# A change to a kernel

A Trainium2 kernel in raw Bass. Each change is traced through the code before it is run; then its result is given, and at the end why.

## The inputs

From the reference program:

~~~python
kernel_name = 'mk_gps_d1_gnn_r32_1e6ff2'
~~~

The reference program's inputs, by name, type and shape:

~~~text
x: float32 [3125, 256]
src: int32 [53125]
dst: int32 [53125]
edge_attr_64: float32 [53125, 64]
L0_gnn_u: float32 [64, 128]
L0_gnn_W1: float32 [448, 512]
L0_gnn_b1: float32 [512]
L0_gnn_W2: float32 [512, 256]
L0_gnn_b2: float32 [256]
L0_mix_Wqkv: float32 [768, 256]
L0_mix_bqkv: float32 [768]
L0_mix_Wproj: float32 [256, 256]
L0_mix_bproj: float32 [256]
L0_mix_temperature: float32 [1, 8, 1, 1]
L0_ffn_router_w: float32 [8, 256]
L0_ffn_w1: float32 [8, 256, 256]
L0_ffn_b1: float32 [8, 256]
L0_ffn_w2: float32 [8, 256, 256]
L0_ffn_b2: float32 [8, 256]
~~~

## The kernel

This version passes the check below. Parts that the changes do not touch are left out, as marked.

~~~python
import concourse.bass as bass
from concourse import mybir
from contextlib import ExitStack
fp32 = mybir.dt.float32
bf16 = mybir.dt.bfloat16
i32 = mybir.dt.int32
u32 = mybir.dt.uint32
ALU = mybir.AluOpType
ACT = mybir.ActivationFunctionType
AX = mybir.AxisListType
def gps_layer(nc, x, src_col, src_row, edge_attr, u_in, W1, b1, W2, b2, WqkvT, bqkv, WprojT, bproj, temperature,
              routerT, ew1, eb1, ew2, eb2, out):
    N, C = x.shape
    P = 125
    T = N // P
    EA = edge_attr.shape[1]
    ET = src_col.shape[1]
    CH = 16
    NCH = ET // CH
    G4 = 4
    NGR = ET // G4
    TW = 80
# ... lines 23 to 29 stand in the diff
    KC = C // 128
    H = temperature.shape[0]
    D = C // H
    E = ew1.shape[0]
    OFF = 16
    QC = OFF * D // 128
    LF = 16 + D + 1
# ... lines 37 to 40 left out
    NS = 2 * N // 128 + E
# ... lines 42 to 53 left out
    with ctx:
        def sb(name, shape, dt=fp32):
            return ctx.enter_context(nc.sbuf_tensor(name, shape, dt))
        def sem(name):
            return ctx.enter_context(nc.semaphore(name))
# ... lines 59 to 62 left out
        x_res = sb("x_res", [P, T, C])
# ... lines 64 to 75 left out
        ones = sb("ones", [128, 128])
        ident = sb("ident", [128, 128])
        upper = sb("upper", [P, P])
        wqkv = sb("wqkv", [128, KC, 3 * C])
        w1x = sb("w1x", [128, KC, HID])
        w1u = sb("w1u", [128, HID])
        w1a = sb("w1a", [EA + 1, HID])
        w2s = sb("w2s", [128, MC, C])
        wproj = sb("wproj", [128, KC, C])
        wr = sb("wr", [128, KC, E])
        NBR = 4 + 2 * E
# ... lines 87 to 92 stand in the diff
        mask = sb("mask", [2 * LF, 2 * VE])
        sq_half = sb("sq_half", [128, 1])
        bias3 = sb("bias3", [3, NBR, C], bf16)
        ones3 = sb("ones3", [3, P], bf16)
        ones3w = sb("ones3w", [3, 128], bf16)
# ... lines 98 to 104 stand in the diff
        exp_i = sb("exp_i", [1, NS], i32)
        row_i = sb("row_i", [1, NS], i32)
        r1 = sb("r1", [128, 16500])
        r1_off = [0]
        def carve(shape, dt=fp32, parts=None, at=None):
            n = 1
            for s in shape[1:]:
                n *= s
            words = (n + 1) // 2 if dt == bf16 else n
            o = r1_off[0] if at is None else at
            if at is None:
                r1_off[0] += words
            assert o + words <= 16500, o + words
            v = r1[0:shape[0], o:o + words]
            if dt != fp32:
                v = v.bitcast(dt)
                if dt == bf16:
                    v = v[:, 0:n]
            if len(shape) == 3:
                v = v.rearrange("p (a b) -> p a b", a=shape[1])
            elif len(shape) == 4:
                v = v.rearrange("p (a b c) -> p a b c", a=shape[1], b=shape[2])
            elif len(shape) == 5:
                v = v.rearrange("p (a b c d) -> p a b c d", a=shape[1], b=shape[2], c=shape[3])
            return v
# ... lines 130 to 140 left out
        sqs = carve([P, 2, C])
        attn = carve([P, 2, C])
        r1_off[0] = max(first_only, r1_off[0])
        xT = carve([128, 2, KC, P])
        kdup = carve([P, 2, H, 2 * D])
        last = carve([P, 2, H, LF])
        mq = carve([128, H // 2, QC, 2 * VW])
        ml = carve([2 * LF, H // 2, 2 * VW])
        attnT = carve([128, 2, KC, P])
        ssq = carve([P, 2, H])
        nm = carve([P, 2, H])
# ... lines 152 to 157 stand in the diff
        hpre2 = carve([128, 2, MC * P])
        after_xl = r1_off[0]
        aggT = carve([EA + 1, T * P])
# ... lines 161 to 184 left out
        both = carve([P, T, E])
        top = carve([P, 2, T])
# ... lines 187 to 203 stand in the diff
        rank8 = sb("rank8", [P, E])
        NW = E * KC * C
# ... lines 206 to 208 left out
        bparts = r2t[0:NBR, T * C + 2 * C:T * C + 2 * C + 3 * C // 2].bitcast(bf16).rearrange("p (a c) -> p a c", a=3)
# ... lines 210 to 212 left out
        phi = r2t[0:P, 0:2 * H * OFF * D].rearrange("p (u h o d) -> p u h o d", u=2, h=H, o=OFF)
        ew1_s = r2t[:, 0:NW].rearrange("p (k n) -> p k n", k=KC)
        ew2_s = r2t[:, NW:2 * NW].rearrange("p (k n) -> p k n", k=KC)
        ps = ctx.enter_context(nc.psum_tensor("ps", [128, 8 * BANK], fp32))
        def bank(b, parts=128, a=0, z=BANK):
            return ps[0:parts, b * BANK + a:b * BANK + z]
        gate = sem("gate")
        src_loaded = sem("src_loaded")
        x_loaded = [sem(f"x_loaded{c}") for c in range(T // XC)]
        b_loaded = sem("b_loaded")
        wqkv_loaded = sem("wqkv_loaded")
        w_loaded = sem("w_loaded")
# ... lines 225 to 234 left out
        sums_ready = sem("sums_ready")
# ... lines 236 to 243 left out
        aggT_ready = sem("aggT_ready")
        agg_one = sem("agg_one")
        pool_step = sem("pool_step")
        bias_ready = sem("bias_ready")
        bias_spread = sem("bias_spread")
        brow_ps = sem("brow_ps")
        x_stats = sem("x_stats")
        mix_init = sem("mix_init")
        std_ready = sem("std_ready")
        rstd_ready = sem("rstd_ready")
# ... lines 254 to 257 left out
        kv_ps = sem("kv_ps")
# ... lines 259 to 275 left out
        q_ps = sem("q_ps")
        qsq_ready = sem("qsq_ready")
        qssq_ready = sem("qssq_ready")
        qinv_ready = sem("qinv_ready")
        qroot_ready = sem("qroot_ready")
        qdup_ready = sem("qdup_ready")
        qlin_ready = sem("qlin_ready")
        qphi_ready = [sem(f"qphi_ready{h}") for h in range(2)]
        qlast_ready = sem("qlast_ready")
        NJ = H + 2
        grp_ps = [sem(f"grp_ps{j}") for j in range(2)]
# ... lines 287 to 290 left out
        attn_ready = sem("attn_ready")
# ... lines 292 to 295 left out
        ew_loaded = sem("ew_loaded")
# ... lines 297 to 318 left out
        table_ready = sem("table_ready")
        routed_rows = [sem(f"routed_rows{c}") for c in range(3)]
        spare_filled = sem("spare_filled")
        xs_loaded = [sem(f"xs_loaded{h}") for h in range(SB)]
# ... lines 323 to 331 stand in the diff
        ys_stored = [sem(f"ys_stored{h}") for h in range(SB)]
        yb_loaded = [sem(f"yb_loaded{g}") for g in range(T // FT)]
# ... lines 334 to 336 left out
        PARTS = ((0, 112), (112, P))
        def wait(eng, s, n):
            if not (isinstance(n, int) and n <= 0):
                eng.wait_ge(s, n)
        def hold(eng, s, n):
            if isinstance(n, int):
                wait(eng, s, n)
            else:
                eng.wait_ge(s, n)
                eng.sem_inc(gate)
# ... lines 347 to 358 left out
        def before1(t):
            return PRE + (3 * min(t, T) + 1) // 2
        def before2(t):
            return before1(T) + min(NGR - before1(T), -(-(NGR - before1(T)) * min(t, T) // (T - 1)))
        def pass1_groups(t):
            return list(range(before1(t), before1(t + 1))) if t < T else []
        def pass2_groups(t):
            return list(range(before2(t), before2(t + 1))) if t < T else []
        def dedup_at(g):
            if g < PRE:
# ... lines 369 to 375 stand in the diff
                return at_[0:P, 0:2 * FT * C].rearrange("p (a t c) -> p a t c", a=2, t=FT)
            w = 2 * FT * C
            return r2t[0:P, (g - 2) * w:(g - 1) * w].rearrange("p (a t c) -> p a t c", a=2, t=FT)
        def step_at(st, d):
            s, h, nth = st
            return s + d, (h + d) % SB, nth + (h + d) // SB
# ... lines 382 to 387 left out
        def some(st):
            return not isinstance(st[0], int) or 0 <= st[0] < NS
        def inside(t):
            return not isinstance(t, int) or 0 <= t < T
# ... lines 392 to 397 left out
        def _(sp):
            def load_rows(c):
                wait(sp, same_ready, CH * (c - 1))
                sp.dma_start(srow[:, c % 2, :], src_row[c * CH:(c + 1) * CH, :].rearrange("c p -> (c p)")
                             .rearrange("(a n) -> a n", a=1).to_broadcast([128, CH * 128])).then_inc(srow_loaded[c % 2], 16)
            def load_edges(c):
                wait(sp, dedup_ps, CH // G4 * (c - 1))
                sp.dma_start(edges[:, c % 2, :, 0:EA], edge_attr.rearrange("(p j) f -> p j f", p=128)[:, c * CH:(c + 1) * CH, :]
                             ).then_inc(edges_loaded[c % 2], 16)
            sp.dma_start(src_i, src_col).then_inc(src_loaded, 16)
            load_rows(0)
            sp.wait_ge(edges_one, 1)
            load_edges(0)
# ... lines 411 to 424 stand in the diff
            sp.wait_ge(dedup_ps, NGR)
            for k in range(G4):
                sp.wait_ge(added[k], 16 * NGR)
                for a, z in PARTS:
                    sp.dma_start(table_sb(k)[a:z], tables[k][0:N, :].rearrange("(p t) f -> p t f", p=P)[a:z]).then_inc(tables_back[k], 16)
            hv = hpre_dram.rearrange("(t p) c -> t p c", p=128)
            def load_hpre(t, u, k):
                if not inside(t):
                    return
                wait(sp, hsum_ready, t - 1)
                sp.dma_start(hpre2[:, u, :], hv[bass.ds(t, 1), :, :].rearrange("a p c -> (a p) c")).then_inc(hpre_back[u], 16)
            sp.wait_ge(x1_ready, T)
            sp.wait_ge(hpre_stored[0], 16 * (T // 2 + 1))
            sp.wait_ge(hpre_stored[1], 16 * (T // 2))
# ... lines 439 to 475 left out
        def _(pool):
# ... lines 477 to 513 left out
            pool.affine_select(out=mask[:, 0:VE], in_=mask[:, 0:VE], compare_op=ALU.is_ge, fill=0.0, base=LF - 1,
                               pattern=[[0, VE]], channel_multiplier=-1).then_inc(consts, 1)
            pool.affine_select(out=mask[:, VE:2 * VE], in_=mask[:, VE:2 * VE], compare_op=ALU.is_ge, fill=0.0, base=-LF,
                               pattern=[[0, VE]], channel_multiplier=1).then_inc(consts, 1)
            def pool_link(ins):
                n[0] += 1
                ins.then_inc(pool_step, 1)
                pool.wait_ge(pool_step, n[0])
            pool_link(pool.memset(ones3[:, :], 1.0))
            pool_link(pool.memset(ones3w[:, :], 1.0))
            pool_link(pool.memset(vn[:, :, :, :], 0.0))
            pool.memset(vr[:, :, :, :], 0.0).then_inc(mix_init, 1)
            pool.memset(vn[:, :, :, D:VE], 1.0 / N).then_inc(mix_init, 1)
            pool.memset(last[:, :, :, LF - 1:LF], 1.0).then_inc(mix_init, 1)
            pool.sem_inc(mix_init)
            for g in range(NGR):
                if g % (CH // G4) == 0:
                    pool.wait_ge(addr_ready, g // (CH // G4) + 1)
                pool.wait_ge(sums_ready, g + 1)
                for k in range(G4):
# ... lines 534 to 537 left out
                    pool.indirect_dma_start(out=tables[k], out_offset=bass.IndirectOffsetOnAxis(ap=addr[:, j:j + 1], axis=0),
                                            in_=sums[:, j % OR, :], in_offset=None, compute_op=ALU.add).then_inc(added[k], 16)
            pool.wait_ge(x1_ready, T)
            pool.memset(aggT[EA:EA + 1, :], 1.0).then_inc(agg_one, 1)
# ... lines 542 to 559 left out
            def scatter_outputs(sts):
                for s, h, nth in filter(some, sts):
                    hold(pool, ys_ready, s + 1)
                    hold(pool, idx_ready, s + 1)
                    pool.indirect_dma_start(out=youts, out_offset=bass.IndirectOffsetOnAxis(ap=y_idx[:, h:h + 1], axis=0),
                                            in_=ys[:, h, :], in_offset=None, bounds_check=2 * N - 1, oob_is_err=False).then_inc(ys_stored[h], 16)
# ... lines 566 to 573 stand in the diff
            load(bias_rows[4 + E:4 + 2 * E, :], eb2, b_loaded)
# ... lines 575 to 594 stand in the diff
                wait(act, added[G4 - 1], 16 * (g - OR // G4 + 2))
                r0 = g % (OR // G4) * G4
                act.activation(sums[:, r0:r0 + G4, 0:F], bank(b, 128, c0, c0 + G4 * F).rearrange("p (k f) -> p k f", k=G4),
                               ACT.Copy).then_inc(sums_ready, 1)
            def x_sums(c):
                act.wait_ge(x_loaded[c], 32)
                for t in range(c * XC, (c + 1) * XC):
                    act.activation(x_dev[:, t % XC, :], x_res[:, t, :], ACT.Copy, accum_out=x_sum[:, t:t + 1]).then_inc(x_stats, 1)
                act.wait_ge(x_stats, c * (2 * XC + 2) + XC)
                here = slice(c * XC, (c + 1) * XC)
                act.activation(neg_mean[:, here], x_sum[:, here], ACT.Copy, scale=-1.0 / C).then_inc(x_stats, 1)
            def x_squares(c):
                here = slice(c * XC, (c + 1) * XC)
                act.wait_ge(x_stats, c * (2 * XC + 2) + XC + 1)
                for t in range(c * XC, (c + 1) * XC):
                    act.activation(x_dev[:, t % XC, :], x_res[:, t, :], ACT.Square, bias=neg_mean[:, t:t + 1],
                                   accum_out=rstd[:, t:t + 1]).then_inc(x_stats, 1)
                act.wait_ge(x_stats, c * (2 * XC + 2) + 2 * XC + 1)
                act.activation(rstd[:, here], rstd[:, here], ACT.Copy, scale=1.0 / C, bias=LN_EPS).then_inc(x_stats, 1)
# ... lines 614 to 624 stand in the diff
            def xT_copy(t, u):
                if not inside(t):
# ... lines 627 to 629 left out
                act.activation(xT[:, u, :, :], bank(0, 128, 0, KC * P).rearrange("p (k c) -> p k c", k=KC),
                               ACT.Copy).then_inc(xT_ready, 1)
            def pass1(t, u, k):
                if inside(t):
# ... lines 634 to 637 left out
                    act.activation(kdup[:, u, :, :].rearrange("p h (a d) -> p h a d", a=2),
                                   bank(1 + u, P, 0, C).rearrange("p (h d) -> p h d", h=H).unsqueeze(2)
                                   .to_broadcast([P, H, 2, D]), ACT.Copy).then_inc(kdup_ready, 1)
                    wait(act, m_added, t - 1)
                    act.activation(vn[:, u, :, 0:D], bank(1 + u, P, C, 2 * C).rearrange("p (h d) -> p h d", h=H),
                                   ACT.Copy, scale=1.0 / N).then_inc(vn_ready, 1)
                    act.activation(phi[:, u, :, 0, :], bank(1 + u, P, 0, C).rearrange("p (h d) -> p h d", h=H),
                                   ACT.Square).then_inc(ksq_ready, 1)
                    hold(act, xT_ready, t + 1)
                    act.activation(xT_all[:, :, bass.ds(t * P, P)], xT[:, u, :, :], ACT.Copy).then_inc(xT_kept, 1)
# ... lines 648 to 651 left out
                    act.activation(rr[:, u, :], r2[:, u, :], ACT.Sqrt).then_inc(rk_ready, 1)
# ... lines 653 to 660 left out
            def q_square(t, u):
                if not inside(t):
# ... lines 663 to 680 stand in the diff
                wait(act, attnT_ps, t + 1)
                act.activation(attnT[:, u, :, :], bank(7, 128, 0, KC * P).rearrange("p (k c) -> p k c", k=KC),
                               ACT.Copy).then_inc(attnT_ready, 1)
            def pass2(t, u, k):
                if inside(t):
                    for j in range(NJ):
                        rows = 2 * LF if j == H else 128
                        if j < NJ - 1:
                            wait(act, grp_ps[j % 2], split(t, j))
                            wait(act, y_added, t * (H // 2 + 1) + max(j // 2 - 1, 0))
                            act.activation(phT[0:rows, j // 2 % 2 * 2 + j % 2, :], bank(1 + j % 2, rows, 0, QC * P),
                                           ACT.Copy).then_inc(grp_ready[j % 2], 1)
                        else:
                            wait(act, grp_ps[j % 2], split(t, j))
                            wait(act, hpre_stored[u], k * 16)
# ... lines 696 to 717 stand in the diff
                act.wait_ge(aggT_ps, b + 1)
                act.activation(aggT[0:EA, b * BPB * P:b * BPB * P + nb], bank((0, 7, 5, 6)[b % 4], EA, 0, nb),
                               ACT.Copy).then_inc(aggT_ready, 1)
            def relu(t, u):
                if not inside(t):
# ... lines 723 to 749 left out
            def xsT_copy(st):
                if not some(st):
                    return
                s, h, nth = st
                wait(act, xs_ps, s + 1)
                wait(act, eh_ps, s - 1)
                act.activation(xsT[:, h % 2, :], bank(h % 2, 128, 0, C), ACT.Copy).then_inc(xsT_ready, 1)
            def gelu(st):
                if not some(st):
# ... lines 759 to 772 stand in the diff
                act.wait_ge(ys_stored[h], 16 * ((NS - h + SB - 1) // SB))
            act.wait_ge(ey_ps, NS)
            for g in range(T // FT):
                for a, z in PARTS:
                    act.dma_start(outputs_of(g)[a:z, 1, :, :], youts[N:2 * N, :]
                                 .rearrange("(p t) c -> p t c", p=P)[a:z, g * FT:(g + 1) * FT, :]).then_inc(yb_loaded[g], 16)
            for g in range(1, T // FT, 2):
                act.wait_ge(yb_added, g + 1)
                for a, z in PARTS:
                    act.dma_start(out.rearrange("(p t) c -> p t c", p=P)[a:z, g * FT:(g + 1) * FT, :],
                                 x_res[a:z, g * FT:(g + 1) * FT, :]).then_inc(stored, 16)
        @block.tensor
        def _(pe):
            mm = pe.matmul
            def dedup(g):
# ... lines 788 to 791 left out
                wait(pe, sums_ready, g - 1 if g < PRE else g)
# ... lines 793 to 798 left out
            for b in (3, 4, 5, 6, 7):
                mm(bank(b), lhsT=zeros[:, 0:128], rhs=zeros[:, 0:1].to_broadcast([128, BANK]), start=True, stop=False, skip_group_check=True)
            for g in range(PRE):
                dedup(g)
            pe.wait_ge(wqkv_loaded, 16)
            pe.wait_ge(bias_spread, 48)
            def xT_of(t, u):
                if not inside(t):
                    return
                wait(pe, xn_ready, t + 1)
                wait(pe, xT_ready, t)
                wait(pe, sums_ready, before1(t - 1) + 1 if t else PRE)
                for k in range(KC):
                    m = pe.transpose(bank(0, 128, k * P, (k + 1) * P), xn[:, u, k * 128:(k + 1) * 128], ident[0:P, 0:P])
                m.then_inc(xT_ps, 1)
            def project(dst, xt, c0, width):
                for k in range(KC):
                    mm(dst, lhsT=xt[:, k, :], rhs=wqkv[:, k, c0:c0 + width], start=(k == 0), stop=False)
                return mm(dst, lhsT=ones3[:, :], rhs=bias3[:, c0 // C:(c0 + width) // C, :].rearrange("p a c -> p (a c)"), start=False, stop=True)
# ... lines 818 to 836 left out
            def pass1(t, u, k):
                gs = pass1_groups(t)
                if inside(t):
# ... lines 840 to 843 left out
                    project(bank(1 + u, P), xT[:, u], C, 2 * C).then_inc(kv_ps, 1)
# ... lines 845 to 852 left out
            def queries(t, u):
# ... lines 854 to 862 stand in the diff
                pe.wait_ge(m_copied, g + 1)
                if g >= 2:
                    pe.wait_ge(mT_taken, g - 1)
                for c in range(QC):
# ... lines 867 to 873 stand in the diff
                    wait(pe, qphi_ready[0], t + 1)
                if j == H // 2:
                    wait(pe, qphi_ready[1], t + 1)
# ... lines 877 to 914 left out
            def y_T(t, u):
                if not inside(t):
# ... lines 917 to 922 stand in the diff
            def attn_T(t, u):
                if not inside(t):
                    return
                wait(pe, attn_ready, t + 1)
# ... lines 927 to 932 left out
            def proj(t, u):
# ... lines 934 to 936 left out
                dst = bank(7, P, 256, 256 + C)
                for k in range(KC):
                    mm(dst, lhsT=attnT[:, u, k, :], rhs=wproj[:, k, :], start=(k == 0), stop=False)
                mm(dst, lhsT=ones3[:, :], rhs=bias3[:, 3, :], start=False, stop=True).then_inc(proj_ps, 1)
            def pass2(t, u, k):
# ... lines 942 to 948 stand in the diff
                    queries(t + 2, u)
# ... lines 950 to 969 stand in the diff
                    y_T(t - 1, 1 - u)
# ... lines 971 to 1030 left out
            pe.wait_ge(table_ready, 1)
            pe.wait_ge(ew_loaded, 16 * 2 * KC)
            def xs_T(st):
                if not some(st):
                    return
                s, h, nth = st
                wait(pe, xs_loaded[h], nth * 16 + 16)
# ... lines 1038 to 1041 left out
            def layer(dst, xt, w, bias_row, col):
                for k in range(KC):
                    mm(dst, lhsT=xt[:, k * 128:(k + 1) * 128], rhs=w[:, k, bass.ds(col, C)], start=(k == 0), stop=False)
                return mm(dst, lhsT=ones3w[:, :], rhs=bias3[:, bias_row:bias_row + E, :].rearrange("p e c -> p (e c)")[:, bass.ds(col, C)],
# ... lines 1046 to 1067 stand in the diff
                s, h, nth = st
                wait(pe, hT_ready, s + 1)
                hold(pe, ys_ready, s - 1)
                layer(bank(6 + h % 2, 128, 0, C), hT[:, h % 2, :], ew2_s, 4 + E, col).then_inc(ey_ps, 1)
            def expert_steps(sts):
                cols = [expert_of(step_at(sts[0], -1)), expert_of(sts[0])]
# ... lines 1074 to 1085 stand in the diff
            n = [0]
            def link(ins):
                n[0] += 1
                ins.then_inc(dve_step, 1)
                v.wait_ge(dve_step, n[0])
# ... lines 1091 to 1097 left out
            def compare(g):
                if g >= NGR:
                    return
                c, h, _ = edge_sum(g * G4)
                v.wait_ge(srow_loaded[h], 16 * (c // 2 + 1))
                wait(v, dedup_ps, g - SR // G4 + 1)
                for j in range(g * G4, (g + 1) * G4):
                    v.scalar_tensor_tensor(same[:, j % SR, :], srow[:, h, j % CH * 128:(j % CH + 1) * 128], src_f[:, j:j + 1],
                                           below[:, :], ALU.is_equal, ALU.mult, accum_out=rank[:, j:j + 1]).then_inc(same_ready, 1)
                if (g + 1) * G4 % CH == 0:
                    here = slice(c * CH, (c + 1) * CH)
# ... lines 1109 to 1115 stand in the diff
            link(v.tensor_copy(bparts[:, 0, :], bias_rows[:, :]))
            link(v.tensor_tensor(brest[:, :], bias_rows[:, :], bparts[:, 0, :], ALU.subtract))
# ... lines 1118 to 1125 stand in the diff
                v.reciprocal(rstd[:, here], rstd[:, here]).then_inc(rstd_ready, 1)
            x_scales(0)
            def xn_of(t, u):
                if not inside(t):
                    return
                wait(v, xT_ps, t - 1)
                v.wait_ge(rstd_ready, t // XC + 1)
                v.tensor_scalar(xn[:, u, :], x_res[:, bass.ds(t, 1), :].rearrange("p a c -> p (a c)"),
                                neg_mean[:, bass.ds(t, 1)], rstd[:, bass.ds(t, 1)], ALU.add, ALU.mult).then_inc(xn_ready, 1)
            def heads(ap, w):
                return ap.rearrange("p (h d) -> p h d", h=H) if w is None else ap.unsqueeze(2).to_broadcast([P, H, w])
            def keys(t, u):
# ... lines 1138 to 1141 left out
                v.tensor_reduce(ssq[:, u, :], phi[:, u, :, 0, :], AX.X, ALU.add).then_inc(ssq_ready, 1)
# ... lines 1143 to 1168 left out
            def xr(t, u):
# ... lines 1170 to 1172 left out
                v.tensor_copy(xT[:, u, :, :], xT_all[:, :, bass.ds(t * P, P)]).then_inc(xr_ready, 1)
            def norm_a(t, u):
                if not inside(t):
                    return
                wait(v, qsq_ready, t + 1)
                v.tensor_reduce(ssq[:, u, :], heads(sqs[:, u, :], None), AX.X, ALU.add).then_inc(qssq_ready, 1)
                wait(v, qssq_ready, t + 1)
                link(v.tensor_scalar(nm[:, u, :], ssq[:, u, :], SC2, EPS2, ALU.mult, ALU.max))
                v.reciprocal(r2[:, u, :], nm[:, u, :]).then_inc(qinv_ready, 1)
# ... lines 1182 to 1201 stand in the diff
                    return
                wait(v, qlin_ready, t + 1)
                v.tensor_tensor(last[:, u, :, 0:16], last[:, u, :, 16:32], last[:, u, :, 32:48], ALU.mult).then_inc(qlast_ready, 1)
            def x1(t, u):
                if not inside(t):
                    return
                wait(v, proj_ps, t + 1)
                xv = x_res[:, bass.ds(t, 1), :].rearrange("p a c -> p (a c)")
                v.tensor_tensor(xv, bank(7, P, 256, 256 + C), xv, ALU.add).then_inc(x1_ready, 1)
# ... lines 1211 to 1216 left out
            def normalise(t, u):
# ... lines 1218 to 1223 left out
                v.tensor_tensor(heads(attn[:, u, :], None), yv[:, :, 0:D], heads(ry[:, u, :], D), ALU.mult).then_inc(attn_ready, 1)
            def pass2(t, u, k):
# ... lines 1226 to 1234 left out
                for g in pass2_groups(t):
                    compare(g + 2)
            v.wait_ge(kv_ps, T)
# ... lines 1238 to 1245 stand in the diff
            norm_a(0, 0)
            for g in range(H // 2):
                v.wait_ge(mT_ps, g + 1)
                v.tensor_scalar(mq[:, g, 0, :], bank(1 + g % 2, 128, 0, 128), sq_half[:, 0:1], None, ALU.mult)
# ... lines 1250 to 1253 left out
            v.tensor_tensor(ml.rearrange("p g (a e) -> p g a e", a=2)[:, :, :, 0:VE],
                            bank(3, 2 * LF, 0, H * VE).rearrange("p (g a e) -> p g a e", g=H // 2, a=2),
                            mask[:, :].rearrange("p (a e) -> p a e", a=2).unsqueeze(1).to_broadcast([2 * LF, H // 2, 2, VE]),
                            ALU.mult).then_inc(m_ready, 1)
# ... lines 1258 to 1389 left out
            choose(2)
            place(2)
# ... lines 1392 to 1417 stand in the diff
                s, h, nth = st
                wait(v, xs_loaded[h], nth * 16 + 16)
                wait(v, ys_stored[h], nth * 16)
                v.tensor_copy(y_idx[:, h:h + 1], xs[:, h, C + 1:XF]).then_inc(idx_ready, 1)
            def weigh(st):
                if not some(st):
                    return
                s, h, nth = st
                wait(v, ey_ps, s + 1)
                wait(v, ys_stored[h], nth * 16)
# ... lines 1428 to 1436 stand in the diff
                xv = x_res[:, g * FT:(g + 1) * FT, :]
                v.wait_ge(yb_loaded[g], 64)
                link(v.tensor_tensor(xv, xv, outputs_of(g)[:, 0, :, :], ALU.add))
                v.tensor_tensor(xv, xv, outputs_of(g)[:, 1, :, :], ALU.add).then_inc(yb_added, 1)
# ... lines 1441 to 1468 left out
~~~

## The check

Each version is built for the chip and then run in the instruction-level simulator with its race detector on. The run must end, and the outputs must be finite and agree with the reference within bounds. A version can fail by a data race, a semaphore race, a deadlock, NaN or inf, wrong values, a read of memory that it has not written, or a refusal by the build. The simulator fills memory that was never written with NaN and refuses most reads of bytes that still belong to an earlier tile.

## Change 1, to the kernel above

~~~diff
--- before.py
+++ after.py
@@ -23,7 +23,7 @@
     TROWS = 3328
     SR = 16
     OR = 32
-    PRE = 8
+    PRE = 4
     XC = 5
     HID = W1.shape[1]
     MC = HID // 128
@@ -87,6 +87,7 @@
         bias_rows = sb("bias_rows", [NBR, C])
         u0 = sb("u0", [128, 1])
         temp = sb("temp", [P, H])
+        temp2 = sb("temp2", [P, H])
         x_sum = sb("x_sum", [P, T])
         neg_mean = sb("neg_mean", [P, T])
         rstd = sb("rstd", [P, T])
@@ -98,7 +99,9 @@
         dst_row = sb("dst_row", [P, T])
         reg_start = sb("reg_start", [128, E])
         reg_part = sb("reg_part", [128, E])
-        step_row = sb("step_row", [1, NS])
+        step_row = sb("step_row", [128, NS])
+        b1_cols = sb("b1_cols", [128, KC, E])
+        step_bias = sb("step_bias", [128, KC, NS])
         pad_rows = sb("pad_rows", [128, XF])
         pad_idx = sb("pad_idx", [128, E], u32)
         row_idx = sb("row_idx", [P, 2, T], u32)
@@ -152,6 +155,7 @@
         r2 = carve([P, 2, H])
         rr = carve([P, 2, H])
         rq = carve([P, 2, H])
+        rq2 = carve([P, 2, H])
         ry = carve([P, 2, H])
         r1_off[0] = 0
         xl_all = carve([P, T, XF])
@@ -187,17 +191,17 @@
         red = carve([P, T])
         e_n = carve([128, E])
         e_i = carve([128, E], i32)
-        e_pad = carve([1, E])
-        e_end = carve([1, E])
-        past = carve([1, NS, E])
-        pasts = carve([1, NS, E])
-        exp_f = carve([1, NS])
-        row_f = carve([1, NS])
+        e_pad = carve([128, E])
+        e_end = carve([128, E])
+        past = carve([128, NS, E])
+        pasts = carve([128, NS, E])
+        exp_f = carve([128, NS])
+        row_f = carve([128, NS])
         r1_off[0] = after_xl
         xs = carve([128, SB, XF])
         xsT = carve([128, 2, C])
-        hg = carve([128, 2, C])
         hT = carve([128, 2, C])
+        w1_now = carve([128, 2, KC, C])
         ys = carve([128, SB, C])
         y_idx = carve([128, SB], u32)
         FT = 5
@@ -323,9 +327,8 @@
         xs_ps = sem("xs_ps")
         xsT_ready = sem("xsT_ready")
         eh_ps = sem("eh_ps")
-        hg_ready = sem("hg_ready")
-        hg_ps = sem("hg_ps")
         hT_ready = sem("hT_ready")
+        w1_copied = sem("w1_copied")
         ey_ps = sem("ey_ps")
         ys_ready = sem("ys_ready")
         idx_ready = sem("idx_ready")
@@ -369,7 +372,9 @@
                 return g % 2, 250
             if g < before1(T):
                 return 0, 250
-            return (6, 0)[next(t for t in range(T) if g < before2(t + 1)) % 2], 0
+            return 5, 0
+        def q_home(u):
+            return bank((0, 6)[u], P, 0, C)
         def outputs_of(g):
             if g < 2:
                 at_ = (srow[:, :, :].rearrange("p h c -> p (h c)").bitcast(fp32), sums[:, :, :].rearrange("p r f -> p (r f)"))[g]
@@ -411,14 +416,36 @@
             sp.wait_ge(zero_ready, 1)
             for k in range(G4):
                 sp.dma_start(tables[k].rearrange("(p r) f -> p (r f)", p=128), zero_rows).then_inc(tables_zeroed[k], 16)
-            for c in range(1, 3):
-                load_rows(c)
-                load_edges(c)
-                if c == 1:
-                    sp.wait_ge(bias_ready, 1)
-                    for m in range(3):
-                        sp.dma_start(bias3[m:m + 1, :, :], bparts[:, m, :]).then_inc(bias_spread, 16)
-            for c in range(3, NCH):
+            xv = x.rearrange("(p t) c -> p t c", p=P)
+            def load_x(c):
+                for a, z in PARTS:
+                    sp.dma_start(x_res[a:z, c * XC:(c + 1) * XC, :], xv[a:z, c * XC:(c + 1) * XC, :]).then_inc(x_loaded[c], 16)
+            def load_late(dst, s, slow=False):
+                sp.dma_start(dst, s, allow_slow_non_contiguous=slow).then_inc(w_loaded, 16)
+            load_rows(1)
+            load_edges(1)
+            sp.wait_ge(bias_ready, 1)
+            for m in range(3):
+                sp.dma_start(bias3[m:m + 1, :, :], bparts[:, m, :]).then_inc(bias_spread, 16)
+            load_x(1)
+            load_rows(2)
+            load_edges(2)
+            for c in range(2, T // XC):
+                load_x(c)
+            load_rows(3)
+            load_edges(3)
+            load_late(w1x[:, :, :], W1[0:C, :].rearrange("(k p) n -> p k n", p=128))
+            load_late(w1a[0:EA, :], W1[C:C + EA, :])
+            load_late(w1u[:, :], W1[C + EA:C + EA + 128, :])
+            load_late(w1a[EA:EA + 1, :], b1.rearrange("(a n) -> a n", a=1))
+            load_late(u0[:, :], u_in[0:1, :].rearrange("a p -> p a"), slow=True)
+            for k in range(KC):
+                load_late(b1_cols[:, k, :], eb1[:, k * 128:(k + 1) * 128].rearrange("e p -> p e"), slow=True)
+            load_late(temp[:, :], temperature.rearrange("(a n) -> a n", a=1).to_broadcast([P, H]))
+            load_late(wproj[:, :, :], WprojT.rearrange("(k p) n -> p k n", p=128))
+            load_late(w2s[:, :, :], W2.rearrange("(k p) n -> p k n", p=128))
+            load_late(wr[:, :, :], routerT.rearrange("(k p) n -> p k n", p=128))
+            for c in range(4, NCH):
                 load_rows(c)
                 load_edges(c)
             sp.wait_ge(same_ready, ET)
@@ -566,8 +593,8 @@
             steps(pool, scatter_outputs, SB, 0)
         @block.scalar
         def _(act):
-            def load(dst, s, done=w_loaded, slow=False):
-                act.dma_start(dst, s, allow_slow_non_contiguous=slow).then_inc(done, 16)
+            def load(dst, s, done):
+                act.dma_start(dst, s).then_inc(done, 16)
             load(bias_rows[0:3, :], bqkv.rearrange("(a n) -> a n", a=3), b_loaded)
             load(bias_rows[3:4, :], bproj.rearrange("(a n) -> a n", a=1), b_loaded)
             load(bias_rows[4:4 + E, :], eb1, b_loaded)
@@ -575,20 +602,9 @@
             act.wait_ge(bias_zeroed, 1)
             load(bias_more[3:4, :], b2.rearrange("(a n) -> a n", a=1), b_loaded)
             xv = x.rearrange("(p t) c -> p t c", p=P)
-            for c in range(T // XC):
-                for a, z in PARTS:
-                    load(x_res[a:z, c * XC:(c + 1) * XC, :], xv[a:z, c * XC:(c + 1) * XC, :], x_loaded[c])
-                if c == 0:
-                    load(wqkv[:, :, :], WqkvT.rearrange("(k p) n -> p k n", p=128), wqkv_loaded)
-            load(w1x[:, :, :], W1[0:C, :].rearrange("(k p) n -> p k n", p=128))
-            load(w1a[0:EA, :], W1[C:C + EA, :])
-            load(w1u[:, :], W1[C + EA:C + EA + 128, :])
-            load(w1a[EA:EA + 1, :], b1.rearrange("(a n) -> a n", a=1))
-            load(u0[:, :], u_in[0:1, :].rearrange("a p -> p a"), slow=True)
-            load(temp[:, :], temperature.rearrange("(a n) -> a n", a=1).to_broadcast([P, H]))
-            load(wproj[:, :, :], WprojT.rearrange("(k p) n -> p k n", p=128))
-            load(w2s[:, :, :], W2.rearrange("(k p) n -> p k n", p=128))
-            load(wr[:, :, :], routerT.rearrange("(k p) n -> p k n", p=128))
+            for a, z in PARTS:
+                load(x_res[a:z, 0:XC, :], xv[a:z, 0:XC, :], x_loaded[0])
+            load(wqkv[:, :, :], WqkvT.rearrange("(k p) n -> p k n", p=128), wqkv_loaded)
             def sums_copy(g):
                 b, c0 = dedup_at(g)
                 act.wait_ge(dedup_ps, g + 1)
@@ -614,11 +630,11 @@
                 act.wait_ge(x_stats, (c + 1) * (2 * XC + 2))
                 act.activation(rstd[:, here], rstd[:, here], ACT.Sqrt).then_inc(std_ready, 1)
             act.wait_ge(sums_zeroed, 1)
-            for g in range(4):
+            for g in range(2):
                 sums_copy(g)
             x_sums(0)
             x_squares(0)
-            for g in range(4, PRE):
+            for g in range(2, PRE):
                 sums_copy(g)
             for k in range(G4):
                 act.wait_ge(tables_zeroed[k], 16)
@@ -663,18 +679,12 @@
                     return
                 wait(act, q_ps, t + 1)
                 wait(act, qssq_ready, t - 1)
-                act.activation(sqs[:, u, :], bank((0, 6)[u], P, 0, C), ACT.Square).then_inc(qsq_ready, 1)
+                act.activation(sqs[:, u, :], q_home(u), ACT.Square).then_inc(qsq_ready, 1)
             def q_root(t, u):
                 if not inside(t):
                     return
                 wait(act, qinv_ready, t + 1)
                 act.activation(rr[:, u, :], r2[:, u, :], ACT.Sqrt).then_inc(qroot_ready, 1)
-            def q_rows(t, u):
-                if not inside(t):
-                    return
-                wait(act, qdup_ready, t + 1)
-                wait(act, grp_ps[0], (t - 2) * (NJ // 2) + (H // 2 + 1))
-                act.activation(last[:, u, :, 16:16 + D], kdup[:, u, :, 0:D], ACT.Copy).then_inc(qlin_ready, 1)
             def attn_copy(t, u):
                 if not inside(t):
                     return
@@ -696,22 +706,19 @@
                             act.activation(hpre[:, u, :], bank(1 + j % 2, 128, 0, MC * P), ACT.Copy).then_inc(grp_ready[j % 2], 1)
                             hold(act, grp_ready[j % 2], split(t, j))
                             act.dma_start(hpre_dram[bass.ds(t * 128, 128), :], hpre[:, u, :]).then_inc(hpre_stored[u], 16)
-                        if j in (3, 5, 7) and len(pass2_groups(t)) > (j - 3) // 2:
-                            sums_copy(pass2_groups(t)[(j - 3) // 2])
+                        for g in pass2_groups(t)[{5: 0, 7: 1, 8: 2}.get(j, NGR):][:1]:
+                            sums_copy(g)
                         if j == 2:
                             q_square(t + 2, u)
                         if j == 4:
                             q_root(t + 2, u)
                         if j == 5:
                             attn_copy(t - 1, 1 - u)
-                        if j == 7:
-                            q_rows(t + 2, u)
                 else:
                     attn_copy(t - 1, 1 - u)
             for t in range(2):
                 q_square(t, t)
                 q_root(t, t)
-                q_rows(t, t)
             tiles(pass2, 2)
             for b in range(NBK):
                 nb = min(BPB, T - b * BPB) * P
@@ -759,14 +766,18 @@
                     return
                 s, h, nth = st
                 wait(act, eh_ps, s + 1)
-                wait(act, hg_ps, s - 1)
-                act.activation(hg[:, h % 2, :], bank(2 + h % 2, 128, 0, C), ACT.Gelu).then_inc(hg_ready, 1)
+                wait(act, ey_ps, s - 1)
+                for k in range(KC):
+                    z = act.activation(hT[:, h % 2, k * 128:(k + 1) * 128], bank(2 + h % 2, 128, k * 128, (k + 1) * 128), ACT.Gelu,
+                                       bias=step_bias[:, k, bass.ds(s, 1)])
+                z.then_inc(hT_ready, 1)
             def expert_steps(sts):
                 for st in sts:
                     xsT_copy(step_at(st, 2))
                     gelu(step_at(st, 1))
             xsT_copy((0, 0, 0))
             xsT_copy((1, 1, 0))
+            act.wait_ge(table_ready, 1)
             gelu((0, 0, 0))
             steps(act, expert_steps, SB, 2)
             for h in range(SB):
@@ -854,9 +865,11 @@
                 if not inside(t):
                     return
                 wait(pe, xr_ready, t + 1)
-                wait(pe, qdup_ready, t - 1)
-                wait(pe, sums_ready, before2(max(t - 2, 0)))
-                project(bank((0, 6)[u], P, 0, C), xT[:, u], 0, C).then_inc(q_ps, 1)
+                if t < 2:
+                    wait(pe, sums_ready, before1(T))
+                wait(pe, qphi_ready[1], t - 1)
+                wait(pe, qlin_ready, t - 1)
+                project(q_home(u), xT[:, u], 0, C).then_inc(q_ps, 1)
             pe.wait_ge(xT_ready, T)
             queries(0, 0)
             for g in range(H // 2):
@@ -867,7 +880,7 @@
                     m = pe.transpose(bank(1 + g % 2, 128, c * 128, (c + 1) * 128), phi_m[:, g, c * 128:(c + 1) * 128], ident[:, :])
                 m.then_inc(mT_ps, 1)
             pe.wait_ge(m_copied, H // 2)
-            pe.wait_ge(w_loaded, 16 * 9)
+            pe.wait_ge(w_loaded, 16 * 11)
             mm(ps[EA:EA + 1, 7 * BANK:7 * BANK + HID], lhsT=u0[:, :], rhs=w1u[:, :], start=True, stop=True).then_inc(brow_ps, 1)
             def group(t, u, j):
                 if j == 0:
@@ -917,6 +930,7 @@
                     return
                 wait(pe, yT_ready, t + 1)
                 wait(pe, attn_ready, t)
+                wait(pe, sums_ready, before2(t + 1))
                 for g in range(H // 2):
                     m = pe.transpose(bank(5, P, g * 2 * VW, (g + 1) * 2 * VW), yT[:, g * P:(g + 1) * P], ident[:, :])
                 m.then_inc(y_ps, 1)
@@ -942,7 +956,7 @@
                 if inside(t):
                     def sums_of(k):
                         if len(pass2_groups(t)) > k:
-                            wait(pe, qdup_ready, min(t + 2, T))
+                            wait(pe, attn_ready, t)
                             dedup(pass2_groups(t)[k])
                     group(t, u, 0)
                     group(t, u, 1)
@@ -950,20 +964,20 @@
                     group(t, u, 2)
                     group(t, u, 3)
                     outputs(t, u, 0)
-                    sums_of(0)
                     y_T(t - 1, 1 - u)
                     group(t, u, 4)
                     group(t, u, 5)
                     outputs(t, u, 1)
-                    sums_of(1)
+                    sums_of(0)
                     attn_T(t - 1, 1 - u)
                     group(t, u, 6)
                     group(t, u, 7)
                     outputs(t, u, 2)
-                    sums_of(2)
+                    sums_of(1)
                     proj(t - 1, 1 - u)
                     group(t, u, 8)
                     outputs(t, u, 3)
+                    sums_of(2)
                     group(t, u, 9)
                     outputs(t, u, 4)
                 else:
@@ -1046,22 +1060,18 @@
                           start=False, stop=True)
             def expert_of(st):
                 return pe.value_load(exp_i[0:1, bass.ds(st[0], 1)], min_val=0, max_val=(E - 1) * C) if some(st) else None
-            def hidden(st, col):
+            def hidden(st):
                 if not some(st):
                     return
                 s, h, nth = st
                 wait(pe, xsT_ready, s + 1)
-                hold(pe, hg_ready, s - 1)
-                layer(bank(2 + h % 2, 128, 0, C), xsT[:, h % 2, :], ew1_s, 4, col).then_inc(eh_ps, 1)
-            def hidden_T(st):
-                if not some(st):
-                    return
-                s, h, nth = st
-                wait(pe, hg_ready, s + 1)
-                wait(pe, hT_ready, s - 1)
-                for k in range(KC):
-                    m = pe.transpose(bank(4 + h % 2, 128, k * 128, (k + 1) * 128), hg[:, h % 2, k * 128:(k + 1) * 128], ident[:, :])
-                m.then_inc(hg_ps, 1)
+                hold(pe, hT_ready, s - 1)
+                wait(pe, w1_copied, s + 1)
+                for m in range(KC):
+                    for k in range(KC):
+                        z = mm(bank(2 + h % 2, 128, m * 128, (m + 1) * 128), lhsT=w1_now[:, h % 2, k, m * 128:(m + 1) * 128],
+                               rhs=xsT[:, h % 2, k * 128:(k + 1) * 128], start=(k == 0), stop=(k == KC - 1))
+                z.then_inc(eh_ps, 1)
             def output(st, col):
                 if not some(st):
                     return
@@ -1074,12 +1084,11 @@
                 for st in sts:
                     xs_T(step_at(st, 2))
                     cols.append(expert_of(step_at(st, 1)))
-                    hidden(step_at(st, 1), cols[-1])
-                    hidden_T(st)
+                    hidden(step_at(st, 1))
                     output(step_at(st, -1), cols[-3])
             xs_T((0, 0, 0))
             xs_T((1, 1, 0))
-            hidden((0, 0, 0), expert_of((0, 0, 0)))
+            hidden((0, 0, 0))
             steps(pe, expert_steps, SB, 2)
         @block.vector
         def _(v):
@@ -1109,7 +1118,7 @@
                     v.wait_ge(same_ready, (c + 1) * CH)
                     link(v.scalar_tensor_tensor(rank[:, here], rank[:, here], 1.0, src_off[:, here], ALU.is_equal, ALU.mult))
                     v.tensor_scalar(addr[:, here], rank[:, here], spare_row[:, 0:1], None, ALU.add).then_inc(addr_ready, 1)
-            for g in range(4):
+            for g in range(PRE):
                 compare(g)
             v.wait_ge(b_loaded, 16 * 5)
             link(v.tensor_tensor(bias_rows[:, :], bias_rows[:, :], bias_more[:, :], ALU.add))
@@ -1118,8 +1127,6 @@
             link(v.tensor_copy(bparts[:, 1, :], brest[:, :]))
             link(v.tensor_tensor(brest[:, :], brest[:, :], bparts[:, 1, :], ALU.subtract))
             v.tensor_copy(bparts[:, 2, :], brest[:, :]).then_inc(bias_ready, 1)
-            for g in range(4, PRE):
-                compare(g)
             def x_scales(c):
                 v.wait_ge(std_ready, c + 1)
                 here = slice(c * XC, (c + 1) * XC)
@@ -1182,20 +1189,24 @@
             def norm_b(t, u):
                 if not inside(t):
                     return
+                qv = heads(q_home(u), None)
+                wait(v, qinv_ready, t + 1)
+                link(v.tensor_tensor(rq2[:, u, :], r2[:, u, :], temp2[:, :], ALU.mult))
+                v.tensor_tensor(kdup[:, u, :, :].rearrange("p h (a d) -> p h a d", a=2),
+                                qv.unsqueeze(2).to_broadcast([P, H, 2, D]),
+                                rq2[:, u, :].unsqueeze(2).unsqueeze(2).to_broadcast([P, H, 2, D]), ALU.mult).then_inc(qdup_ready, 1)
                 wait(v, qroot_ready, t + 1)
                 link(v.tensor_tensor(rq[:, u, :], rr[:, u, :], temp[:, :], ALU.mult))
-                v.tensor_tensor(kdup[:, u, :, :].rearrange("p h (a d) -> p h a d", a=2),
-                                heads(bank((0, 6)[u], P, 0, C), None).unsqueeze(2).to_broadcast([P, H, 2, D]),
-                                rq[:, u, :].unsqueeze(2).unsqueeze(2).to_broadcast([P, H, 2, D]), ALU.mult).then_inc(qdup_ready, 1)
+                wait(v, grp_ps[0], (t - 2) * (NJ // 2) + (H // 2 + 1))
+                v.tensor_tensor(last[:, u, :, 16:16 + D], qv, heads(rq[:, u, :], D), ALU.mult).then_inc(qlin_ready, 1)
             def products(t, u, g):
                 if not inside(t):
                     return
-                qb = kdup[:, u, :, 0:D]
                 if g == 0:
                     wait(v, qdup_ready, t + 1)
                     wait(v, grp_ps[0], (t - 2) * (NJ // 2) + (H // 2 + 1))
                 hh = slice(g * H // 2, (g + 1) * H // 2)
-                v.tensor_tensor(phi[:, u, hh], qb[:, hh].unsqueeze(2).to_broadcast([P, H // 2, OFF, D]),
+                v.tensor_tensor(phi[:, u, hh], heads(q_home(u), None)[:, hh].unsqueeze(2).to_broadcast([P, H // 2, OFF, D]),
                                 overlapped(kdup, u, g * H // 2, H // 2, 0), ALU.mult).then_inc(qphi_ready[g], 1)
             def pairs(t, u):
                 if not inside(t):
@@ -1238,8 +1249,9 @@
             v.wait_ge(xT_kept, T)
             xr(0, 0)
             xr(1, 1)
-            v.wait_ge(w_loaded, 16 * 9)
+            v.wait_ge(w_loaded, 16 * 11)
             link(v.tensor_scalar(temp[:, :], temp[:, :], SC2, None, ALU.mult))
+            link(v.tensor_tensor(temp2[:, :], temp[:, :], temp[:, :], ALU.mult))
             v.wait_ge(m_added, T)
             for g in range(H // 2):
                 v.tensor_copy(phi_m[:, g, :], bank(4 + g)).then_inc(m_copied, 1)
@@ -1392,26 +1404,31 @@
             link(v.tensor_tensor(e_n, carry, reg_start[:, :], ALU.subtract))
             link(v.tensor_scalar(e_i, e_n, 127.0, None, ALU.add))
             link(v.tensor_scalar(e_i, e_i, -128, None, ALU.bitwise_and))
-            link(v.tensor_copy(e_pad, e_i[0:1, :]))
-            link(v.tensor_tensor_scan(e_end, ones[0:1, 0:E], e_pad, 0.0, ALU.mult, ALU.add))
-            link(v.tensor_tensor(past, step_row[:, :].unsqueeze(2).to_broadcast([1, NS, E]),
-                                 e_end.unsqueeze(1).to_broadcast([1, NS, E]), ALU.is_ge))
+            link(v.tensor_copy(e_pad, e_i))
+            link(v.tensor_tensor_scan(e_end, ones[:, 0:E], e_pad, 0.0, ALU.mult, ALU.add))
+            link(v.tensor_tensor(past, step_row[:, :].unsqueeze(2).to_broadcast([128, NS, E]),
+                                 e_end.unsqueeze(1).to_broadcast([128, NS, E]), ALU.is_ge))
             link(v.tensor_reduce(exp_f, past, AX.X, ALU.add))
-            link(v.tensor_tensor(pasts, past, e_pad.unsqueeze(1).to_broadcast([1, NS, E]), ALU.mult))
+            link(v.tensor_tensor(pasts, past, e_pad.unsqueeze(1).to_broadcast([128, NS, E]), ALU.mult))
             link(v.tensor_reduce(row_f, pasts, AX.X, ALU.add))
             link(v.tensor_tensor(row_f, step_row[:, :], row_f, ALU.subtract))
             link(v.scalar_tensor_tensor(row_f, exp_f, float(REG), row_f, ALU.mult, ALU.add))
             link(v.tensor_scalar(row_f, row_f, float(E * REG), None, ALU.min))
-            link(v.tensor_copy(row_i[:, :], row_f))
+            link(v.tensor_copy(row_i[:, :], row_f[0:1, :]))
+            link(v.tensor_tensor(pasts[:, :, 1:E], past[:, :, 0:E - 1], past[:, :, 1:E], ALU.subtract))
+            link(v.tensor_scalar(pasts[:, :, 0:1], past[:, :, 0:1], -1.0, 1.0, ALU.mult, ALU.add))
+            for k in range(KC):
+                link(v.tensor_tensor(past, pasts, b1_cols[:, k, :].unsqueeze(1).to_broadcast([128, NS, E]), ALU.mult))
+                link(v.tensor_reduce(step_bias[:, k, :], past, AX.X, ALU.add))
             link(v.tensor_scalar(exp_f, exp_f, float(E - 1), float(C), ALU.min, ALU.mult))
-            v.tensor_copy(exp_i[:, :], exp_f).then_inc(table_ready, 1)
-            def hT_copy(st):
+            v.tensor_copy(exp_i[:, :], exp_f[0:1, :]).then_inc(table_ready, 1)
+            def w1_copy(st):
                 if not some(st):
                     return
                 s, h, nth = st
-                wait(v, hg_ps, s + 1)
-                wait(v, ey_ps, s - 1)
-                v.tensor_copy(hT[:, h % 2, :], bank(4 + h % 2, 128, 0, C)).then_inc(hT_ready, 1)
+                col = v.value_load(exp_i[0:1, bass.ds(s, 1)], min_val=0, max_val=(E - 1) * C)
+                wait(v, eh_ps, s - 1)
+                v.tensor_copy(w1_now[:, h % 2, :, :], ew1_s[:, :, bass.ds(col, C)]).then_inc(w1_copied, 1)
             def output_rows(st):
                 if not some(st):
                     return
@@ -1428,9 +1445,13 @@
                 v.tensor_scalar(ys[:, h, :], bank(6 + h % 2, 128, 0, C), xs[:, h, C:C + 1], None, ALU.mult).then_inc(ys_ready, 1)
             def expert_steps(sts):
                 for st in sts:
-                    hT_copy(st)
+                    w1_copy(step_at(st, 2))
                     output_rows(st)
                     weigh(step_at(st, -1))
+            v.wait_ge(table_ready, 1)
+            v.wait_ge(ew_loaded, 16 * 2 * KC)
+            w1_copy((0, 0, 0))
+            w1_copy((1, 1, 0))
             steps(v, expert_steps, SB, 2)
             v.wait_ge(res_ready, T)
             for g in range(T // FT):
~~~

### Trace

1. The hunks in order:
- `PRE` goes from 8 to 4. `temp2`, `b1_cols` and `step_bias` are new, and `step_row` grows to 128 partitions. `rq2` is carved. The routing tables grow to 128 partitions. `hg` goes and `w1_now` comes.
- Semaphores `hg_ready` and `hg_ps` go, and `w1_copied` comes.
- Pass-2 `dedup_at` moves from banks 6/0 to bank 5. `q_home` names banks 0/6.
- SP takes over most x and weight loads. ACT keeps x chunk 0 and `wqkv`.
- ACT loses `q_rows`, and `sums_copy` moves to j = 5, 7, 8. `gelu` writes `hT` directly with a bias.
- PE: `queries`, `y_T` and `sums_of` get new waits, and `w_loaded` becomes 11. `hidden` emits a transposed result.
- DVE: early compares shrink to `PRE`. `norm_b` writes `kdup` and `last`, and `products` reads PSUM. The step table adds a bias, and `w1_copy` replaces `hT_copy`.

2. Load count. `KC*P` ending at column 250 gives KC = 2, so C = 256. `load_late` runs 5 + 2 + 4 = 11 times, matching both `16 * 11` waits. All 11 destinations are distinct. `x_loaded[c]` gets two parts, 32, as `x_sums` asks.

3. Can SP's new order block?
- `load_rows(1)` and `load_edges(1)` wait for 0. `bias_ready` follows compares 0..3, which need only chunk 0 and fill the four-group `same` ring.
- `load_rows(2)` needs `same_ready` 16, which those compares give. `load_edges(2)` needs `dedup_ps` 4, which the four PRE dedups give. They use `sums_copy(0)` and `sums_copy(1)`, already issued by ACT.
- All of x is issued before `load_rows(3)`, which needs `same_ready` 32. `load_edges(3)` needs `dedup_ps` 8. `before1` is 4, 6, 7, 9 for t = 0..3, so group 7 belongs to t = 2, and it uses edge chunk 1.

No cycle appears. The pass-1 compare calls are left out.

4. Bank 5 is shared by y transposes and pass-2 sums. Can they overlap?
- In `pass2(t)`, `y_T(t-1)` waits `sums_ready >= before2(t)`: every group of earlier tiles is copied out. At t = 0 it returns at once.
- `sums_of` follows `y_T(t-1)` and waits `attn_ready >= t`, so `normalise(t-1)` has finished reading.
- Successive dedups wait `sums_ready >= g`, so each is copied before the next.
- The old M accumulator in bank 5 is past `m_copied` 4.

The Trainium skill's PSUM page makes any two engines in one bank and quadrant a collision, even at different columns. These waits order whole-bank use, so that does not arise.

5. ACT against PE in a tile. ACT copies j = 5, then `sums_copy` of the first group, then `attn_copy`. PE runs group 5, `outputs 1`, `sums_of(0)`, `attn_T`. The second sum sits after group 7 and the third after group 8, matching j = 7 and 8. `outputs(t,u,3)` needs copies through j = 7, already issued. The waits face the same way on both queues.

6. Does q in banks 0/6 survive long enough? `queries(t)` waits `qphi_ready[1] >= t-1` and `qlin_ready >= t-1`, so tile t-2 has finished both products and rows. `q_square` is earlier through `qinv_ready`. For t < 2, `sums_ready >= before1(T)` clears pass-1 sums from bank 0. `queries(0,0)` uses bank 0 before M leaves bank 6. Tile 1's call is left out.

7. `norm_b` arithmetic. `rq2 = r2 * temp2` is the square of `rq`; `kdup = q*rq²` and `phi = q*kdup` give the old product. Each DVE instruction has one PSUM tensor. `qdup_ready` is awaited before `kdup` is read, and `qlin_ready` before `pairs`. `temp2` is linked after `temp` is scaled.

8. `norm_b` now carries `wait(v, grp_ps[0], (t - 2) * (NJ // 2) + (H // 2 + 1))`. H = 8 gives five even groups per tile, so this is the end of group 8 of tile t-2, the last reader of that `last` slot. Could DVE block there before `normalise`, which PE needs before group 8? `products` with g = 0 already carries the same wait. The order of calls inside DVE's `pass2` is left out, so a cycle cannot be shown.

9. Step table. `past[e-1] - past[e]`, with `1 - past[0]` for expert 0, is one at the chosen expert. Unused steps get bias zero. `past` is reused only after `pasts` is complete, and every step is linked. `b1_cols` was covered by `w_loaded` 11. `step_row`'s writer is left out; its declaration now spans 128 rows.

10. Expert matmul. `w1_now[:, h%2, k, m*128..]` is K by hidden and `xsT` is K by rows, so each bank half holds hidden by rows, the `hT` layout that `layer` slices as `lhsT`. The second `start` clears bank bits only after the first half is complete. Bias is [128,1], per hidden unit.

11. Expert waits.
- `w1_copy(s)` waits `eh_ps` s-1, so `hidden(s-2)` has left that slot; `hidden(s)` waits `w1_copied` s+1.
- `gelu(s)` waits `ey_ps` s-1, freeing its `hT` slot. `hidden(s)` waits `hT_ready` s-1, freeing bank 2 + h%2. ACT is a strict FIFO by the Trainium skill's TensorE page; the last activation carries the increment.
- At trip s, DVE needs `hidden(s)`, issued on PE's trip s-1. PE's `hidden(s+1)` needs the copy from DVE's trip s-1. The first trips are seeded by copies 0 and 1. At the end `some` stops steps beyond NS.
- DVE awaits `table_ready` and `ew_loaded` before its first copy; ACT awaits `table_ready` before `step_bias`.

The cycle of slots closes.

12. Space. `w1_now` adds 1,024 words where `hg` gave back 512. The `r1` total cannot be formed from printed lines.

13. No printed access is left unordered. The riskiest is bank 5 shared by sums and y transposes, closed by `wait(pe, sums_ready, before2(t + 1))` and `wait(pe, attn_ready, t)`. The residual risk is the earlier group-8 wait in `norm_b`, whose neighbours are left out. The forecast is a pass.

Verdict before the run: it passes the check (chance of passing: 75 in 100).

### Result

The version failed with a data race.

~~~text
RaceCondition: Single-core race (core 0)
READ(ones3) without proper synchronization with prior op WRITE(ones3) which is Pool instruction #34, but this READ is only synchronized with Pool instructions through #33.
Prior Instruction I-604 :  PL Memset out=[dt.bfloat16@ones3_set:[[125, 3], [1, 125]]] mode=Const constant=16256  update:S[pool_step]++1
Current Instruction I-4906 :  PE Matmult out=[dt.float32@ps_set+512:[[4096, 125], [1, 512]]] in=[dt.bfloat16@bias3_set+256:[[5120, 3], [1, 512]], dt.bfloat16@ones3_set:[[125, 3], [1, 125]]] start_tensor_calc=False stop_tensor_calc=True tile_size=(32, 128) tile_position=(0, 0)  update:S[kv_ps]++1
~~~

## Trying a fix

The message says that PE's matmul, the one raising `kv_ps`, reads `ones3` while ordered only behind Pool instruction 33; the memset of `ones3` is Pool instruction 34. That memset raises only `pool_step`, which no printed PE line awaits. Before the change `PRE` was 8. `sums_copy(7)` waited for `added[G4 - 1]` at 16 * (7 - 8 + 2) = 16, and Pool issues that addition after its waits for the linked memsets. `xT_of(0, 0)` then waited for `sums_ready` at 8, ordering PE behind them. `PRE = 4` ends at `sums_copy(3)`, whose count is negative, so that chain is gone. `bias_spread` covers only `bias3`. PE needs a direct wait. A separate semaphore, raised after the linked memsets of `ones3` and `ones3w`, covers both constants, keeps `PRE` at 4 and depends on no left-out count of `pool_step` or `mix_init`.

~~~diff
--- before.py
+++ after.py
@@ -250,4 +250,5 @@
         pool_step = sem("pool_step")
         bias_ready = sem("bias_ready")
+        ones3_ready = sem("ones3_ready")
         bias_spread = sem("bias_spread")
         brow_ps = sem("brow_ps")
@@ -549,4 +550,5 @@
             pool_link(pool.memset(ones3[:, :], 1.0))
             pool_link(pool.memset(ones3w[:, :], 1.0))
+            pool.sem_inc(ones3_ready)
             pool_link(pool.memset(vn[:, :, :, :], 0.0))
             pool.memset(vr[:, :, :, :], 0.0).then_inc(mix_init, 1)
@@ -814,4 +816,5 @@
             pe.wait_ge(wqkv_loaded, 16)
             pe.wait_ge(bias_spread, 48)
+            pe.wait_ge(ones3_ready, 1)
             def xT_of(t, u):
                 if not inside(t):
~~~

Pool raises the new semaphore only after its waits for both memsets, and PE awaits it before its first projection, so every later read of either constant is ordered. No printed Pool wait before that point depends on PE. The change freed two semaphores and took one, so this one restores the old total. The remaining risk is another order that `PRE = 8` supplied in left-out lines, or the earlier group-8 wait in `norm_b`. A pass is more likely than not. Chance of passing: 73 in 100.

The patched version passed the check.

The run confirms that the direct wait removes the race and that no further fault shows in the check; the patched version was not run on a chip. The patch cures the fault and keeps `PRE = 4` and the rest of the change. PE's added wait needs Pool to have passed only its two early memsets and what stands before them in its order, and the same wait covers `ones3w`, whose readers come later on PE.

## Why change 1 failed

The rule, a read must be ordered after its write, comes from the message. Before the change the printed lines ordered the pair only indirectly, through the `added` wait in `sums_copy(7)` and PE's wait for all eight copies at tile 0. The Trainium skill's architecture page says engines run in parallel and synchronise only through semaphores, so a chip has no order here either; an early read would spoil K and V. Whether timing would hide it on a chip was not tested.

The trace in hindsight. Step 3 fell short by testing `PRE = 4` only for blocking: "No cycle appears." It counted `same_ready` and `dedup_ps` but never asked which orderings `sums_copy(4)` to `sums_copy(7)` had carried while they stood before tile 0. Step 13's "No printed access is left unordered" is therefore false, as are its choice of bank 5 as the riskiest place and its forecast of a pass, and no step visited `ones3`.

The assumption was that an operand the diff does not edit keeps its protection. Searching the printed lines for waits on the semaphore raised by `pool_link(pool.memset(ones3[:, :], 1.0))` finds only Pool's own wait on `pool_step`. `pe.wait_ge(bias_spread, 48)` covers `bias3`, filled from DVE's `bparts` by SP. Evaluating the `added` wait for g = 0 to 7 gives -96 up to 16; only g = 7 is a real wait, and `PRE = 4` removes that copy from before tile 0.

The load counts of step 2, the `before1` values of step 3 and the five even groups of step 8 hold.

To carry over. When a change shortens a prologue count such as PRE, evaluate the waits in the iterations that leave the prologue and list which accesses of different engines to the same bytes were ordered only through them, those to operands that the diff does not edit included.
